# A change to a kernel

A Trainium2 kernel in raw Bass. Each change is traced through the code before it is run; then its result is given, and at the end why.

## The inputs

The reference program's inputs, by name, type and shape:

~~~text
L0_attn_x: float32 [16, 256, 128]
L0_attn_Wq: float32 [128, 128]
L0_attn_Wk: float32 [128, 128]
L0_attn_Wv: float32 [128, 128]
L0_attn_Wbeta: float32 [128, 4]
L0_attn_Wo: float32 [128, 128]
L0_attn_g_norm: float32 [32]
L0_ffn_W_r: float32 [128, 128]
L0_ffn_W_k: float32 [128, 128]
L0_ffn_W_v: float32 [128, 128]
L0_ffn_mu_r: float32 [128]
L0_ffn_mu_k: float32 [128]
L1_attn_Wq: float32 [8, 16, 128, 64]
L1_attn_bq: float32 [8, 16, 64]
L1_attn_Wk: float32 [8, 16, 128, 64]
L1_attn_bk: float32 [8, 16, 64]
L1_attn_Wv: float32 [8, 16, 128, 64]
L1_attn_bv: float32 [8, 16, 64]
L1_attn_Wo: float32 [8, 1024, 128]
L1_attn_bo: float32 [8, 128]
L1_attn_ln1_s: float32 [8, 128]
L1_attn_ln1_b: float32 [8, 128]
L1_attn_W1: float32 [8, 128, 512]
L1_attn_b1: float32 [8, 512]
L1_attn_W2: float32 [8, 512, 128]
L1_attn_b2: float32 [8, 128]
L1_attn_ln2_s: float32 [8, 128]
L1_attn_ln2_b: float32 [8, 128]
L1_ffn_weight: float32 [128, 128]
L1_ffn_ln_gamma: float32 [128]
L1_ffn_ln_beta: float32 [128]
L2_attn_Wq: float32 [128, 128]
L2_attn_bq: float32 [128]
L2_attn_Wk: float32 [128, 128]
L2_attn_bk: float32 [128]
L2_attn_Wv: float32 [128, 128]
L2_attn_bv: float32 [128]
L2_ffn_wi_w: float32 [512, 128]
L2_ffn_wo_w: float32 [128, 512]
L2_ffn_lora_As: float32 [8, 16, 128]
L2_ffn_lora_Bs: float32 [8, 512, 16]
L2_ffn_top_k_indices: int32 [2]
L2_ffn_top_k_values: float32 [2]
L3_attn_Wq: float32 [128, 128]
L3_attn_bq: float32 [128]
L3_attn_Wk: float32 [128, 128]
L3_attn_bk: float32 [128]
L3_attn_Wv: float32 [128, 128]
L3_attn_bv: float32 [128]
L3_attn_Wpos: float32 [128, 128]
L3_attn_Wout: float32 [128, 128]
L3_attn_bout: float32 [128]
L3_attn_u_bias: float32 [16, 8]
L3_attn_v_bias: float32 [16, 8]
L3_attn_ln_gamma: float32 [128]
L3_attn_ln_beta: float32 [128]
L3_ffn_w_gate: float32 [352, 128]
L3_ffn_w_up: float32 [352, 128]
L3_ffn_w_down: float32 [128, 352]
~~~

## The kernel

This version passes the check below. Parts that the changes do not touch are left out, as marked.

~~~python
import math
from contextlib import ExitStack
import concourse.bass as bass
import numpy as np
from concourse import mybir
F32 = mybir.dt.float32
I32 = mybir.dt.int32
ALU = mybir.AluOpType
ACT = mybir.ActivationFunctionType
AX = mybir.AxisListType
P = 128
B, T, D = 16, 256, 128
QT = 4
GT = QT * P
G = B * T // GT
NQ = GT // T
TQ = T // P
C_IDENT = 0
C_ONES = C_IDENT + P
C_UPPER = C_ONES + P
C_UPPER_EQ = C_UPPER + P
C_LEVEL = C_UPPER_EQ + P
LEVELS = 7
C_ROPE = C_LEVEL + LEVELS * P
C_COS = C_ROPE + T
C_SIN = C_COS + T
C_KEYS = C_SIN + T
C_EXPERT = C_KEYS + T
C_BLOCK = C_EXPERT + 1
C_NEGHALF = C_BLOCK + P
C_TINY = C_NEGHALF + 32
C_ALL = C_TINY + 1
ARENA = 25728
# ... lines 34 to 59 left out
class Ev:
    def __init__(self, ctx, nc, name, per=1, credit=0):
        self.sem, self.per, self.credit = ctx.enter_context(nc.semaphore(name)), per, credit
    def wait(self, eng, t, k=None):
        eng.wait_ge(self.sem, t * self.per + ((self.per if k is None else k) + self.credit))
    def wait_free(self, eng, t, k=None):
        eng.wait_ge(self.sem, t * self.per + (self.per if k is None else k))
    def grant(self, eng):
        eng.sem_inc(self.sem, self.credit)
def over_groups(eng, parts, gate=None, opening=None):
    most = max(lag for lag, _ in parts)
    first = most + most % 2
    def slot(s):
        if s == most and gate:
            gate()
        for lag, fn in parts:
            if 0 <= s - lag < G:
                fn(s - lag, (s - lag) % 2)
    if opening:
        opening()
    for s in range(first):
        slot(s)
    if most == first and gate:
        gate()
    with eng.Fori(0, (G - first) // 2) as j:
        if opening:
            opening()
        for v in range(2):
            for lag, fn in parts:
                fn(2 * j + (first + v - lag), (first + v - lag) % 2)
    for s in range(G, G + most):
        slot(s)
def over_layers(eng, layers, parts_of, hooks, opening=lambda: None):
    def slot(parts, s, low, high):
        for lag, fn in parts:
            if low <= s - lag < high:
                fn(s - lag, (s - lag) % 2)
    def one_layer(layer, low):
        parts = parts_of(layer)
        opening()
        for s in range(2):
            hooks[s](layer)
            slot(parts, s, low, G)
        hooks[2](layer)
        with eng.Fori(0, (G - 2) // 2) as j:
            opening()
            for v in range(2):
                for lag, fn in parts:
                    fn(2 * j + (2 + v - lag), (v - lag) % 2)
    one_layer(0, 0)
    with eng.Fori(1, layers) as layer:
        one_layer(layer, -G)
    parts = parts_of(layers - 1)
    opening()
    for s in range(G, G + 2):
        slot(parts, s, 0, G)
STAGES = ("ffn0", "attn0", "ffn0", "ffn1", "attn1", "ffn1", "ffn2", "attn2", "ffn2", "ffn3", "attn3", "ffn3")
def macaron(nc, A, out, stages=STAGES):
    ctx = ExitStack()
    with ctx:
        def sb(name, shape, dt=F32):
            return ctx.enter_context(nc.sbuf_tensor(name, shape, dt))
        def sem(name):
            return ctx.enter_context(nc.semaphore(name))
        grants = []
        def ev(name, per=1, credit=0, by=None):
            e = Ev(ctx, nc, name, per, credit)
            if credit:
                grants.append((by, e))
            return e
# ... lines 130 to 132 left out
            def scratch(name, shape):
                size = math.prod(shape[1:])
                at = taken.get(stage, 0)
                taken[stage] = at + size
                assert taken[stage] <= ARENA, (stage, name, taken[stage])
                a = arena[0:shape[0], at:at + size]
                if len(shape) > 2:
                    dims = "abcd"[:len(shape) - 1]
                    a = a.rearrange(f"p ({' '.join(dims)}) -> p {' '.join(dims)}", **dict(zip(dims, shape[1:])))
                return a
            return scratch
        bank = ctx.enter_context(nc.psum_tensor("bank", [P, 8, 512], F32))
# ... lines 145 to 154 left out
        def tiles(g):
            return x[:, bass.ds(g * QT, QT), :]
        def tile(g, q):
            return x[:, bass.ds(g * QT + q, 1), :].rearrange("p a d -> p (a d)")
# ... lines 159 to 171 left out
        xt_ready = ev("xt_ready", credit=2, by="scalar")
        def apart(eng):
            eng.sem_inc(passed[eng.engine], 1)
        def second_ln(n, eps, rep, apply_scale=None):
# ... lines 176 to 208 left out
            def t(g):
                return g + n * G
# ... lines 211 to 338 left out
        if "ffn1" in used:
# ... lines 340 to 359 left out
            LIMIT = float(np.float32(128.0) - np.float32(1e-5))
            MAGIC = 1.5 * 2.0 ** 23
# ... lines 362 to 548 left out
        BLOCK = 16
# ... lines 550 to 566 left out
        if "ffn3" in used:
            scratch = stage_memory("ffn3")
            NBH = QT * FF3 // BLOCK
# ... lines 570 to 752 left out
        def attn2(n, rep):
            stats_dve, rstd_pool, apply_dve, transpose_pe, copy_act = ln_steps(n, 1e-5)
            SC = 0.125
# ... lines 756 to 831 left out
            def exp_act(g, u):
                s = g + rep * G
                for b in range(NQ):
                    a2_negd.wait(nc.scalar, s, b + 1)
                    for i in range(TQ):
                        q = b * TQ + i
                        last = nc.scalar.activation(a2_p[:, q, :], bank[:, 5 + b, i * T:(i + 1) * T], ACT.Exp,
                                                    bias=a2_neg[:, q:q + 1], scale=SC,
                                                    accum_out=a2_sum[:, q:q + 1])
                    last.then_inc(a2_pr.sem, 1)
# ... lines 842 to 984 left out
                def fn(g, u):
                    s = g + rep * G
                    a0_tcopied.wait(nc.tensor, s)
                    if b:
                        a0_o_c.wait(nc.tensor, s, b)
                    for c in range(TQ):
                        at = slice((b * TQ + c) * P, (b * TQ + c + 1) * P)
                        for i in range(2):
                            last = nc.tensor.matmul(bank[:, 3 - i + 3 * c, :].rearrange("p (h t) -> p h t", h=H0),
                                                    a0_T[:, 1, at], a0_Z[:, i, :, at], start=True, stop=True)
                        last.then_inc(a0_gram.sem, 1)
                    for k in range(LEVELS):
                        for c in range(TQ):
                            j = (b * LEVELS + k) * TQ + c
                            if k:
                                a0_next.wait(nc.tensor, s, j - TQ + 1)
                            else:
                                a0_masked.wait(nc.tensor, s, b * TQ + c + 1)
                            for h in range(H0):
                                last = nc.tensor.matmul(bank[:, 2 + 3 * c, h * P:(h + 1) * P], a0_A[:, c, h, :],
                                                        a0_I[:, c, h, :] if k else ident, start=True, stop=True)
                            last.then_inc(a0_ax.sem, 1)
                        for c in range(TQ):
                            j = (b * LEVELS + k) * TQ + c
                            a0_axm.wait(nc.tensor, s, j + 1)
                            for h in range(H0):
                                if k < LEVELS - 1:
                                    nc.tensor.matmul(bank[:, 3 + 3 * c, h * P:(h + 1) * P],
                                                     a0_It[:, c, h, :] if k else ident, a0_X[:, c, h, :],
                                                     start=True, stop=True)
                                last = nc.tensor.matmul(bank[:, 4 + 3 * c, h * P:(h + 1) * P], a0_X[:, c, h, :],
                                                        a0_It[:, c, h, :] if k else ident, start=True, stop=True)
                            last.then_inc(a0_xax.sem, 1)
                    a0_next.wait(nc.tensor, s, (b + 1) * LEVELS * TQ)
                    q0, q1 = b * TQ, b * TQ + 1
                    for h in range(H0):
                        last = nc.tensor.matmul(bank[:, 2, h * DK0:(h + 1) * DK0], a0_It[:, 0, h, :],
                                                a0_vb[:, u, q0, st(h)], start=True, stop=True)
                    last.then_inc(a0_err_p.sem, 1)
                    a0_err_c.wait(nc.tensor, s, TQ * b + 1)
                    nc.tensor.matmul(bank[:, 3, 0:D], a0_qk[:, u, q0, D:2 * D], a0_err[:, 0, :],
                                     start=True, stop=True).then_inc(a0_S_p.sem, 1)
                    a0_S_c.wait(nc.tensor, s, b + 1)
                    nc.tensor.matmul(bank[:, 4, 0:D], a0_T[:, 2, q1 * P:(q1 + 1) * P], a0_S[:],
                                     start=True, stop=True).then_inc(a0_P_p.sem, 1)
                    a0_r_c.wait(nc.tensor, s, b + 1)
                    for h in range(H0):
                        last = nc.tensor.matmul(bank[:, 2, h * DK0:(h + 1) * DK0], a0_It[:, 1, h, :],
                                                a0_r[:, st(h)], start=True, stop=True)
                    last.then_inc(a0_err_p.sem, 1)
                    for h in range(H0):
                        nc.tensor.matmul(bank[:, 5, h * DK0:(h + 1) * DK0], a0_QK[:, 0, h, :], a0_err[:, 0, st(h)],
                                         start=True, stop=True)
                    a0_err_c.wait(nc.tensor, s, TQ * b + 2)
                    nc.tensor.matmul(bank[:, 5, D:2 * D], a0_T[:, 0, q1 * P:(q1 + 1) * P], a0_S[:],
                                     start=True, stop=False)
                    for h in range(H0):
                        last = nc.tensor.matmul(bank[:, 5, D + h * DK0:D + (h + 1) * DK0], a0_QK[:, 1, h, :],
                                                a0_err[:, 1, st(h)], start=False, stop=(h == H0 - 1))
                    last.then_inc(a0_o_p.sem, 1)
# ... lines 1045 to 1057 left out
                def fn(g, u):
                    s = g + rep * G
                    four = lambda a: a.rearrange("p (h t) -> p h t", h=H0)
                    for c in range(TQ):
                        a0_gram.wait(nc.vector, s, b * TQ + c + 1)
                        nc.vector.tensor_tensor(a0_A[:, c, :, :], four(bank[:, 2 + 3 * c, :]), mask(C_UPPER), ALU.mult)
                        nc.vector.tensor_tensor(a0_QK[:, c, :, :], four(bank[:, 3 + 3 * c, :]), mask(C_UPPER_EQ),
                                                ALU.mult).then_inc(a0_masked.sem, 1)
                    for k in range(LEVELS):
                        for c in range(TQ):
                            j = (b * LEVELS + k) * TQ + c
                            a0_ax.wait(nc.vector, s, j + 1)
                            nc.vector.tensor_tensor(a0_X[:, c, :, :], four(bank[:, 2 + 3 * c, :]),
                                                    mask(C_LEVEL + k * P), ALU.mult).then_inc(a0_axm.sem, 1)
                        for c in range(TQ):
                            j = (b * LEVELS + k) * TQ + c
                            a0_xax.wait(nc.vector, s, j + 1)
                            for i, (dst, on) in enumerate(((a0_I, k < LEVELS - 1), (a0_It, True))):
                                if on:
                                    old = dst[:, c, :, :] if k else mask(C_IDENT)
                                    last = nc.vector.tensor_tensor(dst[:, c, :, :], old,
                                                                   four(bank[:, 3 + i + 3 * c, :]), ALU.subtract)
                            last.then_inc(a0_next.sem, 1)
                    a0_err_p.wait(nc.vector, s, TQ * b + 1)
                    nc.vector.tensor_copy(a0_err[:, 0, :], bank[:, 2, 0:D]).then_inc(a0_err_c.sem, 1)
                    a0_S_p.wait(nc.vector, s, b + 1)
                    nc.vector.tensor_tensor(a0_S[:], bank[:, 3, 0:D], table[:, C_BLOCK:C_BLOCK + P], ALU.mult)\
                        .then_inc(a0_S_c.sem, 1)
                    a0_P_p.wait(nc.vector, s, b + 1)
                    nc.vector.tensor_tensor(a0_r[:], a0_vb[:, u, b * TQ + 1, :], bank[:, 4, 0:D], ALU.subtract)\
                        .then_inc(a0_r_c.sem, 1)
                    a0_err_p.wait(nc.vector, s, TQ * b + 2)
                    nc.vector.tensor_copy(a0_err[:, 1, :], bank[:, 2, 0:D]).then_inc(a0_err_c.sem, 1)
                    a0_o_p.wait(nc.vector, s, b + 1)
                    nc.vector.tensor_copy(a0_o[:, b * TQ:(b + 1) * TQ, :],
                                          bank[:, 5, 0:TQ * D].rearrange("p (q d) -> p q d", q=TQ))\
                        .then_inc(a0_o_c.sem, 1)
# ... lines 1095 to 1125 left out
            def program_pool(e):
                if n:
                    x_written.wait(e, n * G - 1)
                nc.gpsimd.memset(a0_Z[:], 0.0).then_inc(a0_zeroed, 1)
                over_groups(e, [(0, rstd_pool), (2, unit_pool), (3, out_pool)])
# ... lines 1131 to 1141 left out
        NL1, HK1, F1 = 8, 1024, 512
        NB1, NF1 = HK1 // P, F1 // P
        if "attn1" in used:
# ... lines 1145 to 1161 left out
            bv1 = sb("bv1", [P, NB1])
            b11 = sb("b11", [P, NF1])
            bd1 = sb("bd1", [P, 6])
# ... lines 1165 to 1175 left out
            a1_h = scratch("a1_h", [P, NF1, GT])
            a1_g2 = scratch("a1_g2", [P, GT])
            a1_r = scratch("a1_r", [P, 2, GT])
            a1_x1 = scratch("a1_x1", [P, GT])
            a1_st = scratch("a1_st", [P, 2, QT, 6])
            a1_mv = scratch("a1_mv", [P, 2, QT, 2])
            a1_rs = scratch("a1_rs", [P, 2, QT])
            a1_xn = scratch("a1_xn", [P, 2, QT, D])
            a1_fin = scratch("a1_fin", [P, 2, GT])
            a1_half0, a1_half1 = sem("a1_half0"), sem("a1_half1")
            a1_wo_loaded = sem("a1_wo_loaded")
            a1_mlp_loaded = sem("a1_mlp_loaded")
            a1_bias_qkv, a1_bias_y, a1_bias_mlp = sem("a1_bias_qkv"), sem("a1_bias_y"), sem("a1_bias_mlp")
            NP1 = 3 * NB1
            a1_proj = ev("a1_proj", per=NP1)
            a1_read = {"k": ev("a1_k_read", per=NB1, credit=NB1, by="scalar"),
# ... lines 1192 to 1200 left out
            a1_outd = ev("a1_outd", per=NB1, credit=4, by="tensor")
            a1_y_act = ev("a1_y_act", credit=1, by="scalar")
            a1_h_psum = ev("a1_h_psum", per=NF1)
            a1_h_act = ev("a1_h_act", per=NF1)
            a1_h2_psum = ev("a1_h2_psum", credit=1, by="tensor")
            a1_h2_act = ev("a1_h2_act", credit=2, by="scalar")
            a1_zt = ev("a1_zt", credit=G, by="scalar")
            a1_x1d = ev("a1_x1d")
            lns = []
            for i in (1, 2):
                lns.append({k: ev(f"a1_ln{i}_{k}", per=2 if k in ("stats", "rstd") else 1,
                                  credit=1 if k == "in" else 0, by="gpsimd") for k in
                            ("in", "turned", "stats", "rstd", "applied", "back")})
            a1_f_copied = ev("a1_f_copied", credit=2, by="gpsimd")
            a1_f_turned = ev("a1_f_turned", credit=2, by="tensor")
            RING1 = (2, 3, 4, 5, 7)
        def attn1(n, rep):
            stats_dve, rstd_pool, apply_dve, transpose_pe, _ = ln_steps(n, 1e-5)
            seqs = lambda a: [a[..., b * T:(b + 1) * T] for b in range(NQ)]
            def zT_of(g):
                if isinstance(g, int):
                    g = g % G
                return zT[:, bass.ds(g * GT, GT)]
            def first_act(g, u):
                xt_psum.wait(nc.scalar, g + n * G)
                apart(nc.scalar)
                nc.scalar.activation(zT_of(g), bank[:, u, :], ACT.Copy).then_inc(xt_ready.sem, 1)
            def weights_sync(sp):
                def one_layer(layer):
                    one = lambda k: A[f"L1_attn_{k}"][bass.ds(layer, 1)]
                    first = isinstance(layer, int)
                    H = HK1 // 2
                    for half, done in enumerate((a1_half0, a1_half1)):
                        if not first:
                            a1_proj.wait(sp, layer * G - 1, NP1 // 2 * (half + 1))
                        for k in "kqv":
                            src = one(f"W{k}").rearrange("l h d k -> d (l h) k")[:, 8 * half:8 * half + 8, :]
                            sp.dma_start(w1p[k][:, half * H:(half + 1) * H].rearrange("p (h k) -> p h k", h=8), src)\
                                .then_inc(done, 16)
                    if not first:
                        a1_outd.wait(sp, layer * G - 1)
                    sp.dma_start(wo1[:], one("Wo").rearrange("l (b p) d -> p (l b) d", p=P)).then_inc(a1_wo_loaded, 16)
                    if not first:
                        a1_h2_psum.wait(sp, layer * G - 1)
                    sp.dma_start(w1a[:], one("W1").rearrange("l d f -> d (l f)")).then_inc(a1_mlp_loaded, 16)
                    sp.dma_start(w1b[:], one("W2").rearrange("l (b p) d -> p (l b) d", p=P))\
                        .then_inc(a1_mlp_loaded, 16)
# ... lines 1248 to 1252 left out
            def steps(layer):
                def turn(g):
                    return layer * G + g
                def proj_pe(i):
                    def fn(g, u):
                        t = turn(g)
                        if i == 0:
                            a1_zt.wait_free(nc.tensor, t)
                        if i % 4 == 0 and isinstance(g, int):
                            nc.tensor.wait_ge((a1_half0, a1_half1)[i // 4], 48 * (layer + 1))
                        for j, k in enumerate("kqv"):
                            m = 3 * i + j
                            old = m - 5 if m >= 5 else m + NP1 - 4 if m < 4 else NP1 - 5
                            a1_read["kqv"[old % 3]].wait(nc.tensor, t if m >= 5 else t - 1, old // 3 + 1)
                            nc.tensor.matmul(bank[:, RING1[m % 5], :], w1p[k][:, i * P:(i + 1) * P], zT_of(g),
                                             start=True, stop=True).then_inc(a1_proj.sem, 1)
                    return fn
                def out_pe(i):
                    def fn(g, u):
                        t = turn(g)
                        a1_attd.wait(nc.tensor, t, i + 1)
                        if i == 0:
                            nc.tensor.wait_ge(a1_wo_loaded, 16 * (layer + 1))
                            a1_y_act.wait(nc.tensor, t - 1)
                            a1_h2_act.wait(nc.tensor, t - 2)
                        nc.tensor.matmul(bank[:, 6, :], wo1[:, i, :], a1_att[:, i % 4, :],
                                         start=(i == 0), stop=(i == NB1 - 1)).then_inc(a1_outd.sem, 1)
                    return fn
                def mlp_pe(g, u):
                    t = turn(g)
                    before = isinstance(g, int) and g < 0
                    nc.tensor.wait_ge(a1_mlp_loaded, 32 * (layer if before else layer + 1))
                    a1_x1d.wait(nc.tensor, t)
                    a1_zt.wait(nc.tensor, t - 1)
                    for i in range(NF1):
                        if i >= 2:
                            a1_h_act.wait(nc.tensor, t, i - 1)
                        nc.tensor.matmul(bank[:, i % 2, :], w1a[:, i * P:(i + 1) * P], a1_x1[:],
                                         start=True, stop=True).then_inc(a1_h_psum.sem, 1)
                    a1_y_act.wait(nc.tensor, t if isinstance(g, int) and g == G - 1 else t + 1)
                    for i in range(NF1):
                        a1_h_act.wait(nc.tensor, t, i + 1)
                        last = nc.tensor.matmul(bank[:, 6, :], w1b[:, i, :], a1_h[:, i, :],
                                                start=(i == 0), stop=(i == NF1 - 1))
                    last.then_inc(a1_h2_psum.sem, 1)
                def turn_in_pe(i):
                    def fn(g, u):
                        lns[i]["in"].wait(nc.tensor, turn(g))
                        for q in range(QT):
                            last = nc.tensor.transpose(bank[:, i, q * P:(q + 1) * P], a1_r[:, i, q * P:(q + 1) * P],
                                                       ident)
                        last.then_inc(lns[i]["turned"].sem, 1)
                    return fn
                def turn_back_pe(i):
                    def fn(g, u):
                        lns[i]["applied"].wait(nc.tensor, turn(g))
                        for q in range(QT):
                            last = nc.tensor.transpose(bank[:, i, q * P:(q + 1) * P], a1_xn[:, i, q, :], ident)
                        last.then_inc(lns[i]["back"].sem, 1)
                    return fn
                def exp_act(i):
                    def fn(g, u):
                        t = turn(g)
                        k, q = (bank[:, RING1[(3 * i + j) % 5], :] for j in range(2))
                        a1_proj.wait(nc.scalar, t, 3 * i + 1)
                        a1_read["v"].wait(nc.scalar, t, i - 1)
                        nc.scalar.activation(a1_ek[:, i % 2, :], k, ACT.Exp, bias=bqk[:, 0, i:i + 1])
                        nc.scalar.activation(a1_kf[:, i % 2, :], k, ACT.Relu, bias=bqk[:, 0, i:i + 1])\
                            .then_inc(a1_read["k"].sem, 1)
                        a1_proj.wait(nc.scalar, t, 3 * i + 2)
                        nc.scalar.activation(a1_eq[:, i % 2, :], q, ACT.Exp, bias=bqk[:, 1, i:i + 1])\
                            .then_inc(a1_qexp.sem, 1)
                    return fn
                def inv_act(i):
                    def fn(g, u):
                        t = turn(g)
                        a1_qfd.wait(nc.scalar, t, i + 1)
                        a1_attd.wait_free(nc.scalar, t, i + 1)
                        for q in range(NQ):
                            last = nc.scalar.activation(seqs(a1_z[:, i % 4, :])[q], seqs(a1_qf[:, i % 4, :])[q],
                                                        ACT.Ln, bias=table[:, C_TINY:C_TINY + 1],
                                                        scale=a1_ksum[:, i % 4, q:q + 1])
                        last.then_inc(a1_ln.sem, 1)
                        a1_ln.wait(nc.scalar, t, i + 1)
                        nc.scalar.activation(a1_z[:, i % 4, :], a1_z[:, i % 4, :], ACT.Exp, scale=-1.0)\
                            .then_inc(a1_inv.sem, 1)
                    return fn
                def gelu_table_act(g, u):
                    nc.scalar.preload_act_table_set("gelu_apprx_tanh_and_others")
                def y_act(g, u):
                    t = turn(g)
                    a1_outd.wait(nc.scalar, t)
                    lns[0]["in"].wait_free(nc.scalar, t)
                    nc.scalar.activation(a1_g[:], bank[:, 6, :], ACT.Gelu_apprx_tanh, bias=bd1[:, 0:1])\
                        .then_inc(a1_y_act.sem, 1)
                def h_act(g, u):
                    t = turn(g)
                    for i in range(NF1):
                        a1_h_psum.wait(nc.scalar, t, i + 1)
                        if i == 0:
                            a1_h2_psum.wait_free(nc.scalar, t)
                        nc.scalar.activation(a1_h[:, i, :], bank[:, i % 2, :], ACT.Gelu_apprx_tanh,
                                             bias=b11[:, i:i + 1]).then_inc(a1_h_act.sem, 1)
                    a1_h2_psum.wait(nc.scalar, t)
                    lns[1]["in"].wait_free(nc.scalar, t)
                    nc.scalar.activation(a1_g2[:], bank[:, 6, :], ACT.Gelu_apprx_tanh, bias=bd1[:, 3:4])\
                        .then_inc(a1_h2_act.sem, 1)
                def exp_table_act(g, u):
                    nc.scalar.preload_act_table_set("natural_log_exp_and_others")
                def back_act(i):
                    def fn(g, u):
                        t = turn(g)
                        lns[i]["back"].wait(nc.scalar, t)
                        if i == 0:
                            lns[1]["in"].wait_free(nc.scalar, t)
                            nc.scalar.activation(a1_x1[:], bank[:, 0, :], ACT.Identity, bias=bd1[:, 2:3],
                                                 scale=bd1[:, 1:2]).then_inc(a1_x1d.sem, 1)
                        else:
                            apart(nc.scalar)
                            nc.scalar.activation(zT_of(g), bank[:, 1, :], ACT.Identity, bias=bd1[:, 5:6],
                                                 scale=bd1[:, 4:5]).then_inc(a1_zt.sem, 1)
                    return fn
                def feature_dve(i):
                    def fn(g, u):
                        t = turn(g)
                        b = [bank[:, RING1[(3 * i + j) % 5], :] for j in range(3)]
                        a1_read["k"].wait(nc.vector, t, i + 1)
                        for q in range(NQ):
                            last = nc.vector.scalar_tensor_tensor(
                                seqs(a1_kf[:, i % 2, :])[q], seqs(a1_ek[:, i % 2, :])[q], 1.0,
                                seqs(a1_kf[:, i % 2, :])[q], ALU.min, ALU.add,
                                accum_out=a1_ksum[:, i % 4, q:q + 1])
                        last.then_inc(a1_kfd.sem, 1)
                        a1_qexp.wait(nc.vector, t, i + 1)
                        nc.vector.tensor_scalar(a1_eq[:, i % 2, :], a1_eq[:, i % 2, :], 1.0, -1.0, ALU.min, ALU.add)\
                            .then_inc(a1_qmin.sem, 1)
                        a1_qmin.wait(nc.vector, t, i + 1)
                        nc.vector.scalar_tensor_tensor(a1_qf[:, i % 4, :], b[1], bqk[:, 1, i:i + 1],
                                                       a1_eq[:, i % 2, :], ALU.add, ALU.max)\
                            .then_inc(a1_read["q"].sem, 1)
                        a1_proj.wait(nc.vector, t, 3 * i + 3)
                        a1_kfd.wait(nc.vector, t, i + 1)
                        for q in range(NQ):
                            last = nc.vector.scalar_tensor_tensor(
                                seqs(a1_kv_terms[:])[q], seqs(b[2])[q], bv1[:, i:i + 1],
                                seqs(a1_kf[:, i % 2, :])[q], ALU.add, ALU.mult,
                                accum_out=a1_kv[:, i % 4, q:q + 1])
                        last.then_inc(a1_read["v"].sem, 1)
                    return fn
                def att_dve(i):
                    def fn(g, u):
                        t = turn(g)
                        a1_read["v"].wait(nc.vector, t, i + 1)
                        a1_inv.wait(nc.vector, t, i + 1)
                        a1_outd.wait_free(nc.vector, t, i + 1)
                        for q in range(NQ):
                            last = nc.vector.scalar_tensor_tensor(
                                seqs(a1_att[:, i % 4, :])[q], seqs(a1_qf[:, i % 4, :])[q], a1_kv[:, i % 4, q:q + 1],
                                seqs(a1_z[:, i % 4, :])[q], ALU.mult, ALU.mult)
                        last.then_inc(a1_attd.sem, 1)
                    return fn
                def norm_stats_dve(i):
                    def fn(g, u):
                        t, e = turn(g), lns[i]
                        e["turned"].wait(nc.vector, t)
                        for q in range(QT):
                            last = nc.vector.bn_stats(a1_st[:, i, q, :], bank[:, i, q * P:(q + 1) * P])
                        last.then_inc(e["stats"].sem, 1)
                        e["stats"].wait(nc.vector, t, 1)
                        apart(nc.vector)
                        for q in range(QT):
                            last = nc.vector.bn_aggr(a1_mv[:, i, q, :], a1_st[:, i, q, :])
                        last.then_inc(e["stats"].sem, 1)
                    return fn
                def norm_dve(i):
                    def fn(g, u):
                        t, e = turn(g), lns[i]
                        e["rstd"].wait(nc.vector, t)
                        for q in range(QT):
                            last = nc.vector.tensor_scalar(a1_xn[:, i, q, :], bank[:, i, q * P:(q + 1) * P],
                                                           a1_mv[:, i, q, 0:1], a1_rs[:, i, q:q + 1],
                                                           ALU.subtract, ALU.mult)
                        last.then_inc(e["applied"].sem, 1)
                    return fn
                def query_pool(i):
                    def fn(g, u):
                        t = turn(g)
                        a = a1_qf[:, i % 4, :]
                        a1_read["q"].wait(nc.gpsimd, t, i + 1)
                        apart(nc.gpsimd)
                        nc.gpsimd.tensor_scalar(a, a, 1.0, 1.0, ALU.add, ALU.mult).then_inc(a1_qfd.sem, 1)
                    return fn
                def residual_pool(i):
                    def fn(g, u):
                        t = turn(g)
                        if i == 0:
                            a1_y_act.wait(nc.gpsimd, t)
                            nc.gpsimd.tensor_tensor(a1_r[:, 0, :], a1_g[:], zT_of(g), ALU.add)\
                                .then_inc(lns[0]["in"].sem, 1)
                        else:
                            a1_h2_act.wait(nc.gpsimd, t)
                            nc.gpsimd.tensor_tensor(a1_r[:, 1, :], a1_g2[:], a1_x1[:], ALU.add)\
                                .then_inc(lns[1]["in"].sem, 1)
                    return fn
                def norm_rstd_pool(i):
                    def fn(g, u):
                        t, e = turn(g), lns[i]
                        e["stats"].wait(nc.gpsimd, t)
                        apart(nc.gpsimd)
                        nc.gpsimd.tensor_scalar(a1_rs[:, i, :], a1_mv[:, i, :, 1], 1e-6, 1.0, ALU.add, ALU.mult)\
                            .then_inc(e["rstd"].sem, 1)
                        e["rstd"].wait(nc.gpsimd, t, 1)
                        nc.gpsimd.tensor_tensor(a1_rs[:, i, :], a1_rs[:, i, :], neghalf[:, 0:QT], ALU.pow)\
                            .then_inc(e["rstd"].sem, 1)
                    return fn
                pe, act, dve, pool = [], [], [], []
                def of(parts, fn, i):
                    parts.append((0, fn(i)) if i >= 0 else (1, fn(i + NB1)))
                for w in range(NB1):
# ... lines 1472 to 1476 left out
                    of(dve, att_dve, w - 2)
                    of(pool, query_pool, w - 1)
                    if w == 2:
                        pe.append((2, mlp_pe))
                        act += [(1, gelu_table_act), (1, y_act), (2, h_act), (1, exp_table_act)]
                        pool += [(1, residual_pool(0)), (2, residual_pool(1))]
                    if w == 3:
                        pe += [(1, turn_in_pe(0)), (2, turn_in_pe(1))]
                        dve += [(1, norm_stats_dve(0)), (2, norm_stats_dve(1))]
                    if w == 4:
                        pool += [(1, norm_rstd_pool(0)), (2, norm_rstd_pool(1))]
                    if w == 5:
                        dve += [(1, norm_dve(0)), (2, norm_dve(1))]
                    if w == 6:
                        pe += [(1, turn_back_pe(0)), (2, turn_back_pe(1))]
                        act += [(1, back_act(0)), (2, back_act(1))]
                return pe, act, dve, pool
            NO_HOOKS = [lambda layer: None] * 3
            def fin_pool(g, u):
                a1_f_turned.wait_free(nc.gpsimd, g)
                nc.gpsimd.tensor_copy(a1_fin[:, u, :], zT_of(g)).then_inc(a1_f_copied.sem, 1)
            def fin_pe(g, u):
                a1_f_copied.wait(nc.tensor, g)
                x_written.wait_free(nc.tensor, g + n * G)
                for q in range(QT):
                    last = nc.tensor.transpose(bank[:, 2 + u, q * P:(q + 1) * P], a1_fin[:, u, q * P:(q + 1) * P],
                                               ident)
                last.then_inc(a1_f_turned.sem, 1)
            def fin_dve(g, u):
                a1_f_turned.wait(nc.vector, g)
                nc.vector.tensor_tensor(tiles(g), bank[:, 2 + u, :].rearrange("p (q d) -> p q d", q=QT), tiles(g),
                                        ALU.add).then_inc(x_written.sem, 1)
# ... lines 1509 to 1515 left out
            def program_act(e):
                if n:
                    x_written.wait(e, n * G - 1)
                over_groups(e, [(0, first_act)])
                def bias(done):
                    def hook(layer):
                        e.wait_ge(done, layer + 1)
                        apart(e)
                    return hook
                over_layers(e, NL1, lambda layer: steps(layer)[1],
                            [bias(a1_bias_qkv), bias(a1_bias_y), bias(a1_bias_mlp)],
                            lambda: nc.scalar.preload_act_table_set("natural_log_exp_and_others"))
            def program_dve(e):
                over_groups(e, [(0, stats_dve), (1, apply_dve)])
                def per_d(first, layer):
                    return cols_d[:].rearrange("p (k l) -> p k l", l=NL1)[:, first:first + 3, bass.ds(layer, 1)]\
                        .rearrange("p k l -> p (k l)")
                def bias_qkv(layer):
                    if not isinstance(layer, int):
                        a1_qexp.wait(e, layer * G - 1)
                        a1_read["v"].wait(e, layer * G - 1)
                    nc.vector.tensor_copy(bqk[:], cols_qk[:].rearrange("p (j l b) -> p j l b", j=2, l=NL1)
                                          [:, :, bass.ds(layer, 1), :].rearrange("p j l b -> p j (l b)"))
                    nc.vector.tensor_copy(bv1[:], cols_v1[:, bass.ds(layer * NB1, NB1)]).then_inc(a1_bias_qkv, 1)
                    e.wait_ge(a1_bias_qkv, layer + 1)
                def bias_y(layer):
                    if not isinstance(layer, int):
                        a1_x1d.wait(e, layer * G - 1)
                    nc.vector.tensor_copy(bd1[:, 0:3], per_d(0, layer)).then_inc(a1_bias_y, 1)
                def bias_mlp(layer):
                    if not isinstance(layer, int):
                        a1_zt.wait(e, layer * G - 1)
                    nc.vector.tensor_copy(b11[:], cols_v1[:, bass.ds(NL1 * NB1 + layer * NF1, NF1)])
                    nc.vector.tensor_copy(bd1[:, 3:6], per_d(3, layer)).then_inc(a1_bias_mlp, 1)
                over_layers(e, NL1, lambda layer: steps(layer)[2], [bias_qkv, bias_y, bias_mlp])
                over_groups(e, [(0, fin_dve)])
            def program_pool(e):
                over_groups(e, [(0, rstd_pool)])
                xt_ready.wait(e, n * G + G - 1)
                over_layers(e, NL1, lambda layer: steps(layer)[3], NO_HOOKS)
                a1_zt.wait(e, NL1 * G - 1)
                over_groups(e, [(0, fin_pool)])
            programs["sync"].append(weights_sync)
# ... lines 1559 to 1563 left out
        if "attn3" in used:
# ... lines 1565 to 1634 left out
            def attn3_weights_dve(dve):
# ... lines 1636 to 1643 left out
                dve.wait_ge(a3_w, 4)
            def attn3_weights_pe(pe):
                pe.wait_ge(a3_w, 3)
                for j in range(3):
# ... lines 1648 to 1657 left out
        def attn3(n, rep):
# ... lines 1659 to 1661 left out
            SC = DH3 ** -0.5
# ... lines 1663 to 1788 left out
            def norm_dve(s, w):
                a3_exp.wait(nc.vector, s, w + 1)
                nc.vector.reciprocal(a3_inv[:, w % 4, :], a3_sum[:, w % 4, :]).then_inc(a3_invd.sem, 1)
                a3_invd.wait(nc.vector, s, w + 1)
                for i in range(TQ):
                    last = nc.vector.tensor_scalar(a3_p[:, w % 4, i, :], a3_p[:, w % 4, i, :],
                                                   a3_inv[:, w % 4, i:i + 1], None, ALU.mult)
                last.then_inc(a3_norm.sem, 1)
# ... lines 1797 to 1857 left out
            def program_dve(e):
                over_groups(e, [(0, stats_dve), (1, apply_dve), (1, stats2_dve), (2, apply2_dve),
                                (4, swap_dve), (4, proj_dve), (5, finish_dve), (4, main_dve)])
# ... lines 1861 to 1966 left out
_OUT = (B, T, D)
def kernel(**inputs):
# ... lines 1969 to 1972 left out
    for name, a in {**inputs, "table": host_table()}.items():
        a = np.ascontiguousarray(a)
        arrays[f"in_{name}_dram"] = a
        args[name] = nc.dram_tensor(f"in_{name}_dram", a.shape, mybir.dt.from_np(a.dtype), kind="ExternalInput").ap()
    out = nc.dram_tensor("out_dram", _OUT, F32, kind="ExternalOutput").ap()
# ... lines 1978 to 1981 left out
~~~

## The check

Each version is built for the chip and then run in the instruction-level simulator with its race detector on. The run must end, and the outputs must be finite and agree with the reference within bounds. A version can fail by a data race, a semaphore race, a deadlock, NaN or inf, wrong values, a read of memory that it has not written, or a refusal by the build. The simulator fills memory that was never written with NaN and refuses most reads of bytes that still belong to an earlier tile. The race detector takes semaphore waits and drains, with what follows from them, as order. Queue order serves between TensorE's matmuls and transposes, except in the row-tile case below; on another engine it does not order a compute instruction's write after an earlier compute instruction's read, whatever the distance. It also counts as data races, when nothing orders them, two engines on one PSUM bank and 32-partition quadrant, reads included; two matmuls from different row tiles of one tiling mode into one bank and quadrant; and two Pool instructions in which different Q7 cores both read or both write the same 16 partitions, the cores being counted from each operand's start partition. A wait on an engine's compute instruction covers its earlier compute instructions. Most reads of SBUF or PSUM bytes last written under another tensor's name are refused, padding included.

## Change 1, to the kernel above

~~~diff
--- before.py
+++ after.py
@@ -97,21 +97,20 @@
     def one_layer(layer, low):
         parts = parts_of(layer)
         opening()
-        for s in range(2):
+        for s in range(4):
             hooks[s](layer)
             slot(parts, s, low, G)
-        hooks[2](layer)
-        with eng.Fori(0, (G - 2) // 2) as j:
+        with eng.Fori(0, (G - 4) // 2) as j:
             opening()
             for v in range(2):
                 for lag, fn in parts:
-                    fn(2 * j + (2 + v - lag), (v - lag) % 2)
+                    fn(2 * j + (4 + v - lag), (v - lag) % 2)
     one_layer(0, 0)
     with eng.Fori(1, layers) as layer:
         one_layer(layer, -G)
     parts = parts_of(layers - 1)
     opening()
-    for s in range(G, G + 2):
+    for s in range(G, G + max(lag for lag, _ in parts)):
         slot(parts, s, 0, G)
 STAGES = ("ffn0", "attn0", "ffn0", "ffn1", "attn1", "ffn1", "ffn2", "attn2", "ffn2", "ffn3", "attn3", "ffn3")
 def macaron(nc, A, out, stages=STAGES):
@@ -1176,16 +1175,15 @@
             a1_h = scratch("a1_h", [P, NF1, GT])
             a1_g2 = scratch("a1_g2", [P, GT])
             a1_r = scratch("a1_r", [P, 2, GT])
-            a1_x1 = scratch("a1_x1", [P, GT])
+            a1_x1 = scratch("a1_x1", [P, 2, GT])
             a1_st = scratch("a1_st", [P, 2, QT, 6])
             a1_mv = scratch("a1_mv", [P, 2, QT, 2])
             a1_rs = scratch("a1_rs", [P, 2, QT])
             a1_xn = scratch("a1_xn", [P, 2, QT, D])
-            a1_fin = scratch("a1_fin", [P, 2, GT])
             a1_half0, a1_half1 = sem("a1_half0"), sem("a1_half1")
             a1_wo_loaded = sem("a1_wo_loaded")
             a1_mlp_loaded = sem("a1_mlp_loaded")
-            a1_bias_qkv, a1_bias_y, a1_bias_mlp = sem("a1_bias_qkv"), sem("a1_bias_y"), sem("a1_bias_mlp")
+            a1_bias = sem("a1_bias")
             NP1 = 3 * NB1
             a1_proj = ev("a1_proj", per=NP1)
             a1_read = {"k": ev("a1_k_read", per=NB1, credit=NB1, by="scalar"),
@@ -1201,7 +1199,7 @@
             a1_outd = ev("a1_outd", per=NB1, credit=4, by="tensor")
             a1_y_act = ev("a1_y_act", credit=1, by="scalar")
             a1_h_psum = ev("a1_h_psum", per=NF1)
-            a1_h_act = ev("a1_h_act", per=NF1)
+            a1_h_act = ev("a1_h_act", per=NF1, credit=1, by="scalar")
             a1_h2_psum = ev("a1_h2_psum", credit=1, by="tensor")
             a1_h2_act = ev("a1_h2_act", credit=2, by="scalar")
             a1_zt = ev("a1_zt", credit=G, by="scalar")
@@ -1209,11 +1207,11 @@
             lns = []
             for i in (1, 2):
                 lns.append({k: ev(f"a1_ln{i}_{k}", per=2 if k in ("stats", "rstd") else 1,
-                                  credit=1 if k == "in" else 0, by="gpsimd") for k in
+                                  credit=i if k == "in" else 0, by="gpsimd") for k in
                             ("in", "turned", "stats", "rstd", "applied", "back")})
             a1_f_copied = ev("a1_f_copied", credit=2, by="gpsimd")
             a1_f_turned = ev("a1_f_turned", credit=2, by="tensor")
-            RING1 = (2, 3, 4, 5, 7)
+            RING1 = (2, 3, 4, 5)
         def attn1(n, rep):
             stats_dve, rstd_pool, apply_dve, transpose_pe, _ = ln_steps(n, 1e-5)
             seqs = lambda a: [a[..., b * T:(b + 1) * T] for b in range(NQ)]
@@ -1262,9 +1260,9 @@
                             nc.tensor.wait_ge((a1_half0, a1_half1)[i // 4], 48 * (layer + 1))
                         for j, k in enumerate("kqv"):
                             m = 3 * i + j
-                            old = m - 5 if m >= 5 else m + NP1 - 4 if m < 4 else NP1 - 5
-                            a1_read["kqv"[old % 3]].wait(nc.tensor, t if m >= 5 else t - 1, old // 3 + 1)
-                            nc.tensor.matmul(bank[:, RING1[m % 5], :], w1p[k][:, i * P:(i + 1) * P], zT_of(g),
+                            old = (m - 4) % NP1
+                            a1_read["kqv"[old % 3]].wait(nc.tensor, t if m >= 4 else t - 1, old // 3 + 1)
+                            nc.tensor.matmul(bank[:, RING1[m % 4], :], w1p[k][:, i * P:(i + 1) * P], zT_of(g),
                                              start=True, stop=True).then_inc(a1_proj.sem, 1)
                     return fn
                 def out_pe(i):
@@ -1274,30 +1272,37 @@
                         if i == 0:
                             nc.tensor.wait_ge(a1_wo_loaded, 16 * (layer + 1))
                             a1_y_act.wait(nc.tensor, t - 1)
-                            a1_h2_act.wait(nc.tensor, t - 2)
                         nc.tensor.matmul(bank[:, 6, :], wo1[:, i, :], a1_att[:, i % 4, :],
                                          start=(i == 0), stop=(i == NB1 - 1)).then_inc(a1_outd.sem, 1)
                     return fn
-                def mlp_pe(g, u):
+                def inner_pe(g, u):
                     t = turn(g)
                     before = isinstance(g, int) and g < 0
                     nc.tensor.wait_ge(a1_mlp_loaded, 32 * (layer if before else layer + 1))
                     a1_x1d.wait(nc.tensor, t)
-                    a1_zt.wait(nc.tensor, t - 1)
+                    a1_zt.wait(nc.tensor, t - 2)
                     for i in range(NF1):
                         if i >= 2:
                             a1_h_act.wait(nc.tensor, t, i - 1)
-                        nc.tensor.matmul(bank[:, i % 2, :], w1a[:, i * P:(i + 1) * P], a1_x1[:],
+                        nc.tensor.matmul(bank[:, i % 2, :], w1a[:, i * P:(i + 1) * P], a1_x1[:, u, :],
                                          start=True, stop=True).then_inc(a1_h_psum.sem, 1)
-                    a1_y_act.wait(nc.tensor, t if isinstance(g, int) and g == G - 1 else t + 1)
-                    for i in range(NF1):
+                def outer_pe(i):
+                    def fn(g, u):
+                        t = turn(g)
                         a1_h_act.wait(nc.tensor, t, i + 1)
-                        last = nc.tensor.matmul(bank[:, 6, :], w1b[:, i, :], a1_h[:, i, :],
+                        if i == 0:
+                            a1_h2_act.wait(nc.tensor, t - 1)
+                        last = nc.tensor.matmul(bank[:, 7, :], w1b[:, i, :], a1_h[:, i, :],
                                                 start=(i == 0), stop=(i == NF1 - 1))
-                    last.then_inc(a1_h2_psum.sem, 1)
+                        if i == NF1 - 1:
+                            last.then_inc(a1_h2_psum.sem, 1)
+                    return fn
                 def turn_in_pe(i):
                     def fn(g, u):
-                        lns[i]["in"].wait(nc.tensor, turn(g))
+                        t = turn(g)
+                        lns[i]["in"].wait(nc.tensor, t)
+                        last_slot = isinstance(g, int) and g == G - 1
+                        a1_h_act.wait(nc.tensor, t - 1 if i == 0 else t if last_slot else t + 1)
                         for q in range(QT):
                             last = nc.tensor.transpose(bank[:, i, q * P:(q + 1) * P], a1_r[:, i, q * P:(q + 1) * P],
                                                        ident)
@@ -1313,7 +1318,7 @@
                 def exp_act(i):
                     def fn(g, u):
                         t = turn(g)
-                        k, q = (bank[:, RING1[(3 * i + j) % 5], :] for j in range(2))
+                        k, q = (bank[:, RING1[(3 * i + j) % 4], :] for j in range(2))
                         a1_proj.wait(nc.scalar, t, 3 * i + 1)
                         a1_read["v"].wait(nc.scalar, t, i - 1)
                         nc.scalar.activation(a1_ek[:, i % 2, :], k, ACT.Exp, bias=bqk[:, 0, i:i + 1])
@@ -1353,9 +1358,11 @@
                             a1_h2_psum.wait_free(nc.scalar, t)
                         nc.scalar.activation(a1_h[:, i, :], bank[:, i % 2, :], ACT.Gelu_apprx_tanh,
                                              bias=b11[:, i:i + 1]).then_inc(a1_h_act.sem, 1)
+                def h2_act(g, u):
+                    t = turn(g)
                     a1_h2_psum.wait(nc.scalar, t)
-                    lns[1]["in"].wait_free(nc.scalar, t)
-                    nc.scalar.activation(a1_g2[:], bank[:, 6, :], ACT.Gelu_apprx_tanh, bias=bd1[:, 3:4])\
+                    lns[1]["in"].wait(nc.scalar, t - 1)
+                    nc.scalar.activation(a1_g2[:], bank[:, 7, :], ACT.Gelu_apprx_tanh, bias=bd1[:, 3:4])\
                         .then_inc(a1_h2_act.sem, 1)
                 def exp_table_act(g, u):
                     nc.scalar.preload_act_table_set("natural_log_exp_and_others")
@@ -1365,7 +1372,7 @@
                         lns[i]["back"].wait(nc.scalar, t)
                         if i == 0:
                             lns[1]["in"].wait_free(nc.scalar, t)
-                            nc.scalar.activation(a1_x1[:], bank[:, 0, :], ACT.Identity, bias=bd1[:, 2:3],
+                            nc.scalar.activation(a1_x1[:, u, :], bank[:, 0, :], ACT.Identity, bias=bd1[:, 2:3],
                                                  scale=bd1[:, 1:2]).then_inc(a1_x1d.sem, 1)
                         else:
                             apart(nc.scalar)
@@ -1375,7 +1382,7 @@
                 def feature_dve(i):
                     def fn(g, u):
                         t = turn(g)
-                        b = [bank[:, RING1[(3 * i + j) % 5], :] for j in range(3)]
+                        b = [bank[:, RING1[(3 * i + j) % 4], :] for j in range(3)]
                         a1_read["k"].wait(nc.vector, t, i + 1)
                         for q in range(NQ):
                             last = nc.vector.scalar_tensor_tensor(
@@ -1451,7 +1458,7 @@
                                 .then_inc(lns[0]["in"].sem, 1)
                         else:
                             a1_h2_act.wait(nc.gpsimd, t)
-                            nc.gpsimd.tensor_tensor(a1_r[:, 1, :], a1_g2[:], a1_x1[:], ALU.add)\
+                            nc.gpsimd.tensor_tensor(a1_r[:, 1, :], a1_g2[:], a1_x1[:, u, :], ALU.add)\
                                 .then_inc(lns[1]["in"].sem, 1)
                     return fn
                 def norm_rstd_pool(i):
@@ -1477,29 +1484,31 @@
                     of(dve, att_dve, w - 2)
                     of(pool, query_pool, w - 1)
                     if w == 2:
-                        pe.append((2, mlp_pe))
-                        act += [(1, gelu_table_act), (1, y_act), (2, h_act), (1, exp_table_act)]
-                        pool += [(1, residual_pool(0)), (2, residual_pool(1))]
+                        pe.append((2, inner_pe))
+                        act += [(1, gelu_table_act), (3, h2_act), (1, y_act), (2, h_act), (1, exp_table_act)]
+                        pool += [(3, residual_pool(1)), (1, residual_pool(0))]
+                    if w >= NB1 - NF1:
+                        pe.append((2, outer_pe(w - (NB1 - NF1))))
                     if w == 3:
-                        pe += [(1, turn_in_pe(0)), (2, turn_in_pe(1))]
-                        dve += [(1, norm_stats_dve(0)), (2, norm_stats_dve(1))]
+                        pe += [(3, turn_in_pe(1)), (1, turn_in_pe(0))]
+                        dve += [(3, norm_stats_dve(1)), (1, norm_stats_dve(0))]
                     if w == 4:
-                        pool += [(1, norm_rstd_pool(0)), (2, norm_rstd_pool(1))]
+                        pool += [(3, norm_rstd_pool(1)), (1, norm_rstd_pool(0))]
                     if w == 5:
-                        dve += [(1, norm_dve(0)), (2, norm_dve(1))]
+                        dve += [(3, norm_dve(1)), (1, norm_dve(0))]
                     if w == 6:
-                        pe += [(1, turn_back_pe(0)), (2, turn_back_pe(1))]
-                        act += [(1, back_act(0)), (2, back_act(1))]
+                        pe += [(3, turn_back_pe(1)), (1, turn_back_pe(0))]
+                        act += [(3, back_act(1)), (1, back_act(0))]
                 return pe, act, dve, pool
-            NO_HOOKS = [lambda layer: None] * 3
+            NO_HOOKS = [lambda layer: None] * 4
             def fin_pool(g, u):
                 a1_f_turned.wait_free(nc.gpsimd, g)
-                nc.gpsimd.tensor_copy(a1_fin[:, u, :], zT_of(g)).then_inc(a1_f_copied.sem, 1)
+                nc.gpsimd.tensor_copy(a1_r[:, u, :], zT_of(g)).then_inc(a1_f_copied.sem, 1)
             def fin_pe(g, u):
                 a1_f_copied.wait(nc.tensor, g)
                 x_written.wait_free(nc.tensor, g + n * G)
                 for q in range(QT):
-                    last = nc.tensor.transpose(bank[:, 2 + u, q * P:(q + 1) * P], a1_fin[:, u, q * P:(q + 1) * P],
+                    last = nc.tensor.transpose(bank[:, 2 + u, q * P:(q + 1) * P], a1_r[:, u, q * P:(q + 1) * P],
                                                ident)
                 last.then_inc(a1_f_turned.sem, 1)
             def fin_dve(g, u):
@@ -1517,13 +1526,13 @@
                 if n:
                     x_written.wait(e, n * G - 1)
                 over_groups(e, [(0, first_act)])
-                def bias(done):
+                def bias(k):
                     def hook(layer):
-                        e.wait_ge(done, layer + 1)
+                        e.wait_ge(a1_bias, 4 * layer + k)
                         apart(e)
                     return hook
                 over_layers(e, NL1, lambda layer: steps(layer)[1],
-                            [bias(a1_bias_qkv), bias(a1_bias_y), bias(a1_bias_mlp)],
+                            [bias(1), bias(2), bias(3), bias(4)],
                             lambda: nc.scalar.preload_act_table_set("natural_log_exp_and_others"))
             def program_dve(e):
                 over_groups(e, [(0, stats_dve), (1, apply_dve)])
@@ -1536,18 +1545,22 @@
                         a1_read["v"].wait(e, layer * G - 1)
                     nc.vector.tensor_copy(bqk[:], cols_qk[:].rearrange("p (j l b) -> p j l b", j=2, l=NL1)
                                           [:, :, bass.ds(layer, 1), :].rearrange("p j l b -> p j (l b)"))
-                    nc.vector.tensor_copy(bv1[:], cols_v1[:, bass.ds(layer * NB1, NB1)]).then_inc(a1_bias_qkv, 1)
-                    e.wait_ge(a1_bias_qkv, layer + 1)
+                    nc.vector.tensor_copy(bv1[:], cols_v1[:, bass.ds(layer * NB1, NB1)]).then_inc(a1_bias, 1)
+                    e.wait_ge(a1_bias, 4 * layer + 1)
                 def bias_y(layer):
                     if not isinstance(layer, int):
                         a1_x1d.wait(e, layer * G - 1)
-                    nc.vector.tensor_copy(bd1[:, 0:3], per_d(0, layer)).then_inc(a1_bias_y, 1)
-                def bias_mlp(layer):
+                    nc.vector.tensor_copy(bd1[:, 0:3], per_d(0, layer)).then_inc(a1_bias, 1)
+                def bias_inner(layer):
+                    if not isinstance(layer, int):
+                        a1_h_act.wait(e, layer * G - 1)
+                    nc.vector.tensor_copy(b11[:], cols_v1[:, bass.ds(NL1 * NB1 + layer * NF1, NF1)])\
+                        .then_inc(a1_bias, 1)
+                def bias_outer(layer):
                     if not isinstance(layer, int):
                         a1_zt.wait(e, layer * G - 1)
-                    nc.vector.tensor_copy(b11[:], cols_v1[:, bass.ds(NL1 * NB1 + layer * NF1, NF1)])
-                    nc.vector.tensor_copy(bd1[:, 3:6], per_d(3, layer)).then_inc(a1_bias_mlp, 1)
-                over_layers(e, NL1, lambda layer: steps(layer)[2], [bias_qkv, bias_y, bias_mlp])
+                    nc.vector.tensor_copy(bd1[:, 3:6], per_d(3, layer)).then_inc(a1_bias, 1)
+                over_layers(e, NL1, lambda layer: steps(layer)[2], [bias_qkv, bias_y, bias_inner, bias_outer])
                 over_groups(e, [(0, fin_dve)])
             def program_pool(e):
                 over_groups(e, [(0, rstd_pool)])
~~~

### Trace

1. Hunks in order.
- `over_layers`: four hooked slots per layer, `Fori` of (G-4)//2 trips, drain up to the largest lag.
- Scratch: `a1_x1` gains two slots, `a1_fin` goes. Three bias semaphores become `a1_bias`.
- Credits: `a1_h_act` 1, `lns[1]["in"]` 2. `RING1` becomes banks 2 to 5.
- `proj_pe`: `old = (m - 4) % NP1`. `out_pe` loses the `a1_h2_act` wait.
- `mlp_pe` splits into `inner_pe` (banks 0, 1) and `outer_pe(i)` (bank 7). `turn_in_pe` gains an `a1_h_act` wait.
- `exp_act` and `feature_dve` index the ring modulo 4. `h2_act` is split off, reading bank 7. `back_act(0)` and `residual_pool(1)` use `a1_x1[:, u, :]`.
- The schedule moves the second norm to lag 3. `fin_*` uses `a1_r`. Four bias hooks, `NO_HOOKS` of length 4.

2. Loop shape. G = 16*256/512 = 8. Layer 0 runs slots 0..3 with g >= 0, then j = 0, 1 give slots 4..7. Lag 3 in the loop gives g = 2j+1+v, so 1..4. Later layers run slots 0..3 with g from -3. The drain runs s = 8, 9, 10, so lag 3 reaches g = 7. Parity `(v - lag) % 2` equals that of 2j+4+v-lag, and G is even, so u alternates across layers. Each token runs once.

3. Ring. Does a projection overwrite an unread bank? m = 5 goes to bank 3 and waits for old = 1 (q of block 0), which sat in bank 3. m = 0 waits for old 20 (v, count 7) at t-1; 24 % 4 = 0, so slot 20 was bank 2. For m < 4 the old values are 20..23, exactly as in the old formula, so initial credits suffice. A q bank is released by the DVE read, which waited `a1_qexp`, so ACT is finished too. The tighter ring makes proj(i) need q of i-1; `feature_dve(i-1)` reads q before v and needs only proj(i-1) and exp(i-1). No cycle appears. The lines that place `exp_act`, `inv_act` and `out_pe` are left out.

4. Bank 6 now has `out_pe` and `y_act` only. `a1_y_act.wait(nc.tensor, t - 1)` closes it, so the lost `a1_h2_act` wait has no remaining object.

5. Bank 7: `outer_pe(0)` waits `a1_h2_act` for t-1, value t+2. At t = 0 that is 2, the credit. Its group spans w = 4..7 with matmuls to other banks between. The Trainium skill's PSUM page says a start clears bits in its own bank and quadrants, and no other matmul of the layer loop targets bank 7, so the sum survives.

6. Banks 0 and 1 in slot s. `inner_pe` for s-2 needs bank 0 free: `a1_x1d.wait(t)` covers `back_act(0)` of s-2, run in slot s-1. Bank 1: `a1_zt.wait(t - 2)` covers token s-4, also slot s-1. For i = 2 the wait value is 4t+1+1, one real increment, so bank 0 was read once. `turn_in_pe(1)` for s-3 waits `a1_h_act` t+1 = s-2, all four reads; `turn_in_pe(0)` for s-1 waits t-1 = s-2. At t = 0 the latter is -4+4+1 = 1, the credit. Drain s = 9: g = 6 waits token 7, whose `h_act` is in that slot. s = 10: g = 7 takes `last_slot` and waits t. Neither hangs.

7. Is `a1_x1` overwritten early? Slot u is written for t, read by `inner_pe` in the next slot and by the Pool at w = 2 two slots on. `back_act(0)` of t+2 uses `lns[1]["in"].wait_free`: value t+3, credit 2, hence t+1 residuals, token t included. PE's read is covered since ACT earlier waited `a1_h_psum` for t. In slot s this asks for residual s-3, already issued at w = 2.

8. `a1_g2`: `lns[1]["in"].wait(t - 1)` is t+2, t real increments, so the previous residual has read it. `a1_r[:, 1]`: the Pool writes after `a1_h2_act`(t), which follows `a1_h2_psum`(t) at w = 7 of the previous slot, after `turn_in_pe(1)` of t-1 at w = 3. `a1_h`: `a1_h2_psum.wait_free(t)` gives completion of t-1.

9. Same-engine reuse in the second norm. `bn_stats` for t overwrites `a1_st` read by `bn_aggr` for t-1. The chain is turned(t), in(t), Pool, which earlier waited stats(t-1); that closes it. `a1_mv` and `a1_xn` follow through PE, which waited applied(t-1) and then issued turn_in(t). `a1_rs` writing follows DVE's stats(t), after its earlier norm.

10. Engine order at w = 2: ACT runs `h2_act`(s-3), `y_act`(s-1), `h_act`(s-2). The first needs `outer_pe(3)` from slot s-1. `h_act` needs `inner_pe`, which no longer waits for `y_act`. The Pool takes residual(1), then residual(0), matching ACT order. At w = 3, 5 and 6 the engines that take both norms put lag 3 first. `outer_pe` at w = 4..7 waits on `h_act` from w = 2.

11. Biases. One DVE-only counter, 4 per layer, each hook in slots 0..3. `bias_y` waits x1d of g = -1, slot 0. `bias_inner` in slot 2 waits `a1_h_act` at layer*8-1, value 4*8*layer+1, completed in slot 1. `bias_outer` in slot 3 waits zt of g = -1, whose lag-3 turn is slot 2; it covers both readers of `bd1[:, 3:6]`. ACT waits 4*layer+k before use.

12. Weights. `w1a` and `w1b` reload after `a1_h2_psum` of layer*8-1, issued in slot 1 at w = 7; `inner_pe` for g = 0 asks for 32*(layer+1) in slot 2. g = -2, -1 take 32*layer. For zT, projection g of a new layer needs zt of the same g: token 0 finishes in slot 3 of the old layer, g = 7 in slot 2 of the new one, before slot 7.

13. Does `a1_r` in the final pass race? `a1_zt.wait(e, NL1 * G - 1)` follows every `turn_in_pe` and earlier Pool write through PE and ACT. Banks 2 and 3 are released too: that zt follows DVE's last norm, after its features. `a1_f_turned` holds the two-slot reuse. Scratch falls by 512 floats net.

14. Table preloads: in drain slots 9 and 10 `gelu_table_act` (lag 1) does not run while `h_act` and `h2_act` do. Slot 9 had the same arrangement before for `h_act`, so the value does not depend on the printed hint. The Trainium skill's ScalarE page adds that a compiler back-end pass places a load before every activation that needs one.

15. Weighing. The riskiest access is the reuse of banks 0 and 1 by lag-1, lag-2 and lag-3 work, closed by `a1_h_act.wait(nc.tensor, t - 1 if i == 0 else t if last_slot else t + 1)` with the x1d and zt waits. The left-out placement lines are the remaining uncertainty. The forecast is a pass.

Verdict before the run: it passes the check (chance of passing: 88 in 100).

### Result

The version passed the check.

## Why change 1 passed

A near version failed with a data race:

~~~text
PsumBankConflict: PSUM bank conflict (core 0): Activation READ(bank) and the earlier PE WRITE(bank) both use PSUM bank 0, partitions 0-31, and nothing orders them: the earlier instruction is PE instruction #3682 and engine Activation is only synchronized with PE instructions through #3673.
Prior Instruction I-2896 :  PE Matmult out=[dt.float32@bank_set+384:[[4096, 128], [1, 128]]] in=[dt.float32@const_table_set:[[2594, 128], [1, 128]], dt.float32@arena_set+22416:[[25728, 128], [1, 128]]] start_tensor_calc=True stop_tensor_calc=True is_transpose=True tile_size=(128, 128) tile_position=(0, 0)  update:S[a1_ln1_turned]++1
[cut]
~~~

From that version to this one:

~~~diff
--- before.py
+++ after.py
@@ -1200,5 +1200,5 @@
             a1_y_act = ev("a1_y_act", credit=1, by="scalar")
             a1_h_psum = ev("a1_h_psum", per=NF1)
-            a1_h_act = ev("a1_h_act", per=NF1)
+            a1_h_act = ev("a1_h_act", per=NF1, credit=1, by="scalar")
             a1_h2_psum = ev("a1_h2_psum", credit=1, by="tensor")
             a1_h2_act = ev("a1_h2_act", credit=2, by="scalar")
@@ -1300,5 +1300,8 @@
                 def turn_in_pe(i):
                     def fn(g, u):
-                        lns[i]["in"].wait(nc.tensor, turn(g))
+                        t = turn(g)
+                        lns[i]["in"].wait(nc.tensor, t)
+                        last_slot = isinstance(g, int) and g == G - 1
+                        a1_h_act.wait(nc.tensor, t - 1 if i == 0 else t if last_slot else t + 1)
                         for q in range(QT):
                             last = nc.tensor.transpose(bank[:, i, q * P:(q + 1) * P], a1_r[:, i, q * P:(q + 1) * P],
~~~

The easiest place to break is PSUM banks 0 and 1. In one slot PE writes them with `inner_pe`, then with the transposes of `turn_in_pe`, while ScalarE's `h_act` still reads the first-layer outputs from `bank[:, i % 2, :]`.

In the kernel before the change, `mlp_pe` ran the second matmuls directly after the first. Its `a1_h_act.wait(nc.tensor, t, i + 1)`, up to i = 3, therefore preceded `turn_in_pe` in PE order. The change moves those waits into `outer_pe` at w = 4 to 7, after `turn_in_pe` at w = 3. The new `a1_h_act.wait(nc.tensor, t - 1 if i == 0 else t if last_slot else t + 1)` restores them: in a middle slot s both calls name token s-2. The credit of 1 makes the value 1 at t = 0, i = 0.

The near version lacks both lines. Its message names an Activation read of bank 0 against a transpose that updates `a1_ln1_turned`. That is `turn_in_pe(0)`; offset 384 is its q = 3. The reader is likely `h_act` at i = 2, though the message does not name it: `inner_pe` waited for the i = 0 read before its own i = 2 matmul.

The deciding rule comes from the check, and the Trainium skill's PSUM page agrees: two engines on one bank and quadrant need an order.

On a chip. No chip run of this version is shown, and a pass in the simulator leaves that open.

The trace in hindsight. The forecast was right. Step 6 decided it, and step 15 named the same wait as the riskiest place; the near version's run confirms that choice.

Recounted: the h_act wait at t = 0 is -4 + 4 + 1 = 1; step 7's t+3 less credit 2 gives t+1 residuals; step 11's value is 32*layer + 1.

Step 14 is loose: "in drain slots 9 and 10 ... `h_act` and `h2_act` do". Both run in slot 9, but in slot 10 lag 2 gives g = 8, so only `h2_act` runs, for g = 7.

Step 6 does not say which removed waits did this work before: those of `mlp_pe`.

The pass settles step 3's doubt about the left-out placement of `exp_act`, `inv_act` and `out_pe`, and the drain, for the simulator.

To carry over. When a fused matmul stage is split and its second half moves later on PE, list the waits that move with it and check each PE write now issued ahead of them into a PSUM bank that ScalarE still reads.
